# A change to a kernel

A Trainium2 kernel in Tile for eight cores. Each change is traced through the code before it is run; then its result is given, and at the end why.

## The inputs

From the reference program:

~~~python
kernel_name = 'mk_seq_postln_d1_jaxref_r8_e4ae38'
~~~

The reference program's inputs, by name, type and shape, before any split over the cores:

~~~text
L0_attn_hidden_states: bfloat16 [1, 1024, 512]
L0_attn_w_in: bfloat16 [1284, 512]
L0_attn_conv_w: bfloat16 [768, 4]
L0_attn_conv_b: bfloat16 [768]
L0_attn_A_log: bfloat16 [4]
L0_attn_D: bfloat16 [4]
L0_attn_dt_bias: bfloat16 [4]
L0_attn_w_out: bfloat16 [512, 512]
L0_attn_ln1_w: bfloat16 [512]
L0_attn_ln2_w: bfloat16 [512]
L0_attn_gate_w: bfloat16 [1792, 512]
L0_attn_up_w: bfloat16 [1792, 512]
L0_attn_down_w: bfloat16 [512, 1792]
L0_ffn_W_gate: bfloat16 [1376, 512]
L0_ffn_W_up: bfloat16 [1376, 512]
L0_ffn_W_down: bfloat16 [512, 1376]
~~~

## The kernel

This version passes the check below. Lines that stand in the diff are not repeated here, as marked.

~~~python
import numpy as np
from concourse import bass, mybir
AF = mybir.ActivationFunctionType
OP = mybir.AluOpType
BF = mybir.dt.bfloat16
F32 = mybir.dt.float32
ET = mybir.EngineType
EPS = 1e-5
MESH = ("core_a", "core_b", "hbm")
F1, F2 = 1792, 1376
N1, N2 = F1 // 4, F2 // 4
def input_shard_spec():
    rows = (MESH, None)
    quad = (("core_b", "hbm"), "core_a")
    return {
        "L0_attn_gate_w": quad,
        "L0_attn_up_w": quad,
        "L0_attn_down_w": rows,
        "L0_attn_w_out": quad,
        "L0_ffn_W_gate": quad,
        "L0_ffn_W_up": quad,
        "L0_ffn_W_down": rows,
    }
def rank_table():
    tab = np.zeros((8, 128, 64), np.float32)
    for r in range(8):
        t = tab[r, :, :56].reshape(128, 7, 8)
        for j in range(7):
            for k in range(8):
                t[:, j, k] = 1.0 if j < k < r else 0.0
            tab[r, :, 56 + j] = 0.0 if j < r else -30000.0
        tab[r, :, 63] = 1.0 if r else 0.0
    return tab
A1, A2 = 256, 192
B1, B2 = N1 - A1, N2 - A2
def blocks(na, nb):
    out = [(0, i, 128) for i in range(0, 4 * na, 128)]
    return out + [(1, i, min(128, 4 * nb - i)) for i in range(0, 4 * nb, 128)]
BLK1, BLK2 = blocks(A1, B1), blocks(A2, B2)
NA1, NA2 = 4 * A1 // 128, 4 * A2 // 128
GRP1 = [[0, 1, 2, 3], [4, 5, 6, 7], [8, 9, 10, 11], [12, 13]]
GRP2 = [[0, 1, 2], [3, 4, 5], [6, 7, 8], [9, 10]]
def kernel(tc, ins, outs):
    nc = tc.nc
    V, A, G, T = nc.vector, nc.scalar, nc.gpsimd, nc.tensor
    x = ins["L0_attn_hidden_states"][0]
    w_in = ins["L0_attn_w_in"]
    tab_d = nc.inline_tensor(rank_table(), name="rank_tab")
    with tc.sbuf_pool(name="sb", bufs=1) as P, tc.psum_pool(name="ps", bufs=1) as PS, \
            tc.manual_schedule(engines={ET.PE, ET.Activation, ET.DVE, ET.Pool}):
        t = lambda shape, dt, name: P.tile(shape, dt, name=name)
        bank = [PS.tile([128, 512], F32, name=f"bank{i}") for i in range(8)]
        flat = lambda ap: ap.rearrange("p a b -> p (a b)")
        xt = t([128, 512], BF, "xt")
        xh = t([4, 512], BF, "xh")
        wdt = t([4, 512], BF, "wdt")
        wx = t([128, 4, 256], BF, "wx")
        wc = t([128, 4, 512], BF, "wc")
        wz = t([128, 4, 512], BF, "wz")
        cw = t([128, 6, 4], BF, "cw")
        gs_ = t([112, 4, 256], BF, "gs_")
        us_ = t([112, 4, 256], BF, "us_")
        os_ = t([128, 256], BF, "os_")
        ds_ = t([64, F1], BF, "ds_")
        Gs_ = t([86, 4, 256], BF, "Gs_")
        Us_ = t([86, 4, 256], BF, "Us_")
        Ds_ = t([64, F2], BF, "Ds_")
# ... lines 68 to 74 stand in the diff
        col = lambda n: ins[n].rearrange("(k p) -> p k", p=128)
        A.preload_act_table_set("natural_log_exp_and_others")
        apid = nc.scalar.partition_id()
        A.dma_start(out=xt[:], in_=x[bass.ds(apid * 128, 128), :])
        A.dma_start(out=xh[:], in_=x[bass.ds(((apid + 7) % 8) * 128 + 124, 4), :])
        A.dma_start(out=tabt[:], in_=tab_d[bass.ds(apid, 1)].rearrange("o p f -> (o p) f"))
        q = nc.sync
        q.dma_start(out=cw[:], in_=ins["L0_attn_conv_w"].rearrange("(b p) j -> p b j", p=128))
# ... lines 83 to 95 stand in the diff
        halfb = t([128, 128], BF, "halfb")
        Ub = t([128, 128], BF, "Ub")
        Lb = t([128, 128], BF, "Lb")
        Lf = t([128, 128], F32, "Lf")
        idb = t([128, 128], BF, "idb")
        idf = t([128, 128], F32, "idf")
        idh = t([128, 128], BF, "idh")
        eps = t([128, 1], F32, "eps")
        nhalf = t([128, 1], F32, "nhalf")
# ... lines 105 to 124 stand in the diff
        def rows_T(src, n, b):
            q = n // 4
            pt = bank[b][:].bitcast(BF)[:, 0:2 * n].rearrange("p (k f) -> p k f", k=2)
            for j in range(4):
                for k in range(2):
                    T.transpose(pt[:, k, j * q:(j + 1) * q], src[:, j, k * 128:(k + 1) * 128], idb[0:q, 0:q])
            return pt
# ... lines 132 to 138 stand in the diff
        sdB = t([128, 14 - NA1, 64], BF, "sdB")
        sFA = t([128, 4, A2], BF, "sFA")
        sFB = t([128, 4, B2], BF, "sFB")
# ... lines 142 to 148 stand in the diff
        gdB = t([128, 8, 14 - NA1, 64], BF, "gdB")
        gFA = t([128, 4, 8, A2], BF, "gFA")
        gFB = t([128, 4, 8, B2], BF, "gFB")
        gDA = t([128, 8, NA2, 64], BF, "gDA")
        gDB = t([128, 8, 11 - NA2, 64], BF, "gDB")
        SA = t([128, 8, 512], BF, "SA")
        fin = t([128, 512], BF, "fin")
        finA = SA
        junk = t([128, 512], BF, "junk")
        junk2 = t([4, 512], BF, "junk2")
        ss1 = t([128, 2], F32, "ss1")
        r1 = t([128, 2], F32, "r1")
        ln1f = t([128, 4], F32, "ln1f")
        ln2f = t([128, 4], F32, "ln2f")
        cwf = t([128, 6, 4], F32, "cwf")
        diag = t([128, 6, 4, 128], BF, "diag")
        def dg(eng, b, js=range(4)):
            for j in js:
                if eng is V:
                    V.tensor_scalar(out=diag[:, b, j], in0=idh[:], scalar1=cwf[:, b, j:j + 1], scalar2=None, op0=OP.mult)
                elif eng is A:
                    A.mul(out=diag[:, b, j], in_=idh[:], mul=cwf[:, b, j:j + 1])
                else:
                    G.tensor_tensor(out=diag[:, b, j], in0=idh[:], in1=cw[:, b, j:j + 1].to_broadcast([128, 128]), op=OP.mult)
        V.memset(ss1[:], 512.0)
        heat(9)
        V.tensor_copy(out=cwf[:], in_=cw[:])
        dg(V, 2)
        dg(A, 4, (0, 1))
        V.tensor_copy(out=ln1f[:], in_=ln1[:])
        A.activation(out=junk[:], in_=xt[:], func=AF.Square, accum_out=ss1[:, 0:1])
        V.scalar_tensor_tensor(out=junk2[:], in0=xh[:], scalar=1.0, in1=xh[:], op0=OP.mult, op1=OP.mult, accum_out=ss1[0:4, 1:2])
        A.activation(out=r1[:], in_=ss1[:], func=AF.Ln, scale=1.0 / 512, bias=eps[:])
        A.activation(out=r1[:], in_=r1[:], func=AF.Exp, scale=-0.5)
        dg(V, 3, (0, 1))
        xn = t([128, 512], BF, "xn")
        xhn = t([4, 512], BF, "xhn")
        V.tensor_scalar(out=xn[:], in0=xt[:], scalar1=r1[:, 0:1], scalar2=None, op0=OP.mult)
        V.tensor_scalar(out=xhn[:], in0=xh[:], scalar1=r1[0:4, 1:2], scalar2=mask[0:4], op0=OP.mult, op1=OP.mult)
        dg(G, 0)
# ... lines 189 to 194 stand in the diff
        pg = rows_T(gs_, N1, 0)
        heat(2)
        wdtT = t([128, 4, 4], BF, "wdtT")
        A.copy(out=flat(wdtT[:]), in_=wdtp)
        xpa, xpb = (bank[b][:, 0:132].bitcast(BF).rearrange("p (k c) -> p k c", k=2) for b in (2, 6))
        xp = [xpa[:, 0], xpa[:, 1], xpb[:, 0], xpb[:, 1]]
        for k in range(4):
            T.transpose(xp[k][:, 4:132], xn[:, k * 128:(k + 1) * 128], idb[:])
        for k in range(4):
# ... lines 204 to 209 stand in the diff
            A.mul(out=xnT[:, k], in_=xp[k], mul=ln1f[:, k:k + 1])
        dg(V, 3, (2,))
        dtv = t([128, 4], F32, "dtv")
        e1 = t([128, 4], F32, "e1")
        a = t([128, 4], F32, "a")
        eA = t([128, 4], F32, "eA")
        dt = t([128, 4], F32, "dt")
        ahi = t([128, 4], BF, "ahi")
        alo = t([128, 4], BF, "alo")
        u = t([128, 6, 132], BF, "u")
        xbc = t([128, 6, 128], BF, "xbc")
        th = t([128, 6, 128], F32, "th")
        px = bank[4][:, 0:396].rearrange("p (b c) -> p b c", b=3)
        pC = bank[5][:, 0:396].rearrange("p (b c) -> p b c", b=3)
        cx = bank[6][:, 0:256].rearrange("p (b c) -> p b c", b=2)
        cC = bank[7][:].rearrange("p (b c) -> p b c", b=4)
        def proj(dst, w, b, rhs, first):
            for k in range(4):
                T.matmul(dst, lhsT=w[:, k, b * 128:(b + 1) * 128], rhs=rhs[:, k], start=(first and k == 0), stop=(k == 3), skip_group_check=True)
        def conv(dst, b, first):
            T.matmul(dst, lhsT=cb[:, b * 128:(b + 1) * 128], rhs=halfr, start=first, stop=False, skip_group_check=True)
            for j in range(4):
                T.matmul(dst, lhsT=diag[:, b, j], rhs=u[:, b, 1 + j:129 + j], start=False, stop=(j == 3), skip_group_check=True)
        pdt = bank[3][:, 0:4]
        A.activation(out=eA[:], in_=hv[:, 1], func=AF.Exp)
        for k in range(4):
            T.matmul(pdt, lhsT=xnT[:, k, 4:132], rhs=wdtT[:, k], start=(k == 0), stop=(k == 3))
        proj(px[:, 0], wx, 0, xnT, True)
        proj(px[:, 1], wx, 1, xnT, False)
        V.tensor_tensor(out=dtv[:], in0=pdt, in1=hv[:, 0], op=OP.add)
        V.scalar_tensor_tensor(out=e1[:], in0=dtv[:], scalar=-1.0, in1=dtv[:], op0=OP.mult, op1=OP.min)
        A.activation(out=e1[:], in_=e1[:], func=AF.Exp)
        A.activation(out=e1[:], in_=e1[:], func=AF.Ln, bias=1.0)
        A.preload_act_table_set("exp_and_others")
        V.tensor_copy(out=u[:, 0:2], in_=px[:, 0:2])
        V.scalar_tensor_tensor(out=dt[:], in0=dtv[:], scalar=0.0, in1=e1[:], op0=OP.max, op1=OP.add)
        V.scalar_tensor_tensor(out=a[:], in0=dt[:], scalar=-1.0, in1=eA[:], op0=OP.mult, op1=OP.mult)
        for b in range(3):
            proj(pC[:, b], wc, b, xnT, b == 0)
        conv(cx[:, 0], 0, True)
        pde, pae = bank[3][:, 8:12], bank[3][:, 16:20]
        T.matmul(pde, lhsT=Lf[:], rhs=a[:], start=True, stop=True)
        T.matmul(pae, lhsT=onesf[:], rhs=a[:], start=True, stop=True)
        conv(cx[:, 1], 1, False)
        proj(px[:, 2], wc, 3, xnT, True)
        V.tensor_copy(out=ahi[:], in_=a[:])
        V.tensor_tensor(out=alo[:], in0=a[:], in1=ahi[:], op=OP.subtract)
        V.tensor_copy(out=u[:, 2:5], in_=pC)
# ... lines 258 to 297 stand in the diff
        X, Bt = XB[:, 0:128], XB[:, 128:256]
        Xw = t([128, 4, 128], BF, "Xw")
        for h in range(4):
            if h == 3:
                A.mul(out=Xw[:, h], in_=X, mul=dde[:, h:h + 1])
            else:
                V.tensor_scalar(out=Xw[:, h], in0=X, scalar1=dde[:, h:h + 1], scalar2=None, op0=OP.mult)
        A.activation(out=flat(th[:, 2:6]), in_=bank[7][:], func=AF.Tanh)
        pS = [bank[1], bank[4]]
        T.matmul(pS[0][:, 0:256], lhsT=Bt, rhs=flat(Xw[:, 0:2]), start=True, stop=True)
# ... lines 308 to 315 stand in the diff
        T.matmul(pcs[:], lhsT=onesb[:], rhs=flat(UA[:, 1]), start=False, stop=True)
# ... lines 317 to 340 stand in the diff
        for h in range(4):
            V.tensor_tensor(out=gm[:, h], in0=tab3, in1=ae[:, :, h].unsqueeze(1).to_broadcast([128, 7, 8]), op=OP.mult)
        gsum = t([128, 4, 7], F32, "gsum")
# ... lines 344 to 354 stand in the diff
                A.mul(out=CE[:, h, j], in_=CE0[:, h], mul=Gj[:, h, j:j + 1])
# ... lines 356 to 375 stand in the diff
            while m:
                n = min(m, w - f0 % w)
# ... lines 378 to 411 stand in the diff
        V.tensor_tensor(out=hT[:, 0:2], in0=bank[2][:, 0:256].rearrange("p (k f) -> p k f", k=2), in1=ln2[:, 0:2].unsqueeze(2).to_broadcast([128, 2, 128]), op=OP.mult)
        ss2 = t([128, 1], F32, "ss2")
        A.activation(out=junk[:], in_=acc[:], func=AF.Square, accum_out=ss2[:])
        names = []
        def rstd(out, src, scale):
            tmp = t([128, 1], F32, f"rs{len(names)}")
            names.append(0)
            V.tensor_scalar(out=tmp[:], in0=src, scalar1=scale, scalar2=EPS, op0=OP.mult, op1=OP.add)
            G.tensor_tensor(out=out, in0=tmp[:], in1=nhalf[:], op=OP.pow)
        def spread(r, b, name):
            dgr = t([128, 128], F32, name + "d")
            o = t([128, 128], F32, name)
            V.tensor_scalar(out=dgr[:], in0=idf[:], scalar1=r, scalar2=None, op0=OP.mult)
            yield
            T.matmul(bank[b][:, 0:128], lhsT=onesf[:], rhs=dgr[:], start=True, stop=True, skip_group_check=True)
            V.tensor_copy(out=o[:], in_=bank[b][:, 0:128])
            yield o
        def slot(wa, wb, o):
            v = [w[:, o:o + 2].rearrange("p k (a g) f -> p k a (g f)", a=2) for w in (wa, wb)]
            return lambda k, part, f0, m: v[part][:, k % 2, k // 2, f0:f0 + m]
        def glu(raw, nraw, norm, blks, groups, wg, wu, wd, acc, name, first, hooks):
            nb = len(blks)
            pairs = [(0, 1), (3, 4), (6, 7)]
            gts = []
            st = {}
            def down(gi):
                grp, gt = gts[gi]
                for i, f in enumerate(grp):
                    m = blks[f][2]
                    T.matmul(acc, lhsT=gt[0:m, i], rhs=wd(f, m), start=(first and f == 0), stop=(f == nb - 1), skip_group_check=True)
            def mm(gi):
                grp = groups[gi]
                pg, pu = (bank[b] for b in pairs[gi % 3])
                src = raw if gi < nraw else st["norm"]
                for w, pp in ((wg, pg), (wu, pu)):
                    for i, f in enumerate(grp):
                        m = blks[f][2]
                        for k in range(4):
                            T.matmul(pp[0:m, i * 128:(i + 1) * 128], lhsT=w(k, *blks[f]), rhs=src[:, k], start=(i == 0 and k == 0), stop=(k == 3), skip_group_check=True)
            def act(gi):
                grp = groups[gi]
                n = len(grp)
                pg, pu = (bank[b] for b in pairs[gi % 3])
                sg = t([128, 512], BF, f"{name}sg{gi}")
                gt = t([128, 4, 128], BF, f"{name}gt{gi}")
                gf = flat(gt[:])
                m = blks[grp[-1]][2]
                spans = [(0, n, 128)] if m == 128 else [(0, n - 1, 128), (n - 1, n, m)]
                for i0, i1, m in spans:
                    cs = slice(i0 * 128, i1 * 128)
                    if gi < nraw:
                        rB = st["rB"][0:m].unsqueeze(1).to_broadcast([m, i1 - i0, 128])
                        v = lambda ap: ap[0:m, cs].rearrange("p (k f) -> p k f", f=128)
                        gn = t([128, 512], BF, f"{name}gn{gi}")
                        sr = t([128, 512], BF, f"{name}sr{gi}")
                        V.tensor_tensor(out=v(gn), in0=v(pg), in1=rB, op=OP.mult)
                        A.activation(out=sg[0:m, cs], in_=gn[0:m, cs], func=AF.Silu)
                        G.tensor_tensor(out=v(sr), in0=v(sg), in1=rB, op=OP.mult)
                        V.tensor_tensor(out=gf[0:m, cs], in0=pu[0:m, cs], in1=sr[0:m, cs], op=OP.mult)
                    else:
                        A.activation(out=sg[0:m, cs], in_=pg[0:m, cs], func=AF.Silu)
                        V.tensor_tensor(out=gf[0:m, cs], in0=pu[0:m, cs], in1=sg[0:m, cs], op=OP.mult)
# ... lines 474 to 480 stand in the diff
                if gi >= 2:
                    if gi >= 3:
                        down(gi - 3)
                mm(gi)
                if gi in hooks:
                    hooks[gi]()
                if gi >= nraw:
# ... lines 488 to 525 stand in the diff
            r = t([128, 1], F32, name + "r")
            V.bn_stats(out=bs[:], in_=src)
# ... lines 528 to 563 stand in the diff
        with tc.collective(replica_groups=[list(range(8))], shared_outs=[finA[:]], sems=1) as cc:
            cc.remote_dma_broadcast_einops(finA[:], fin[:], remote_sem=cc.sems[0], repeat="R p f -> S p R f")
            cc.wait_inc(cc.sems[0], 16, acquire=[finA[:]])
        nc.sync.dma_start(out=outs[0][0].rearrange("(r p) d -> p r d", p=128), in_=finA[:])
~~~

## The check

Each version is built for the chip and then run in the instruction-level simulator with its race detector on. The run must end, and the outputs must be finite and agree with the reference within bounds. A version can fail by a data race, a semaphore race, a deadlock, NaN or inf, wrong values, a read of memory that it has not written, or a refusal by the build. The simulator fills memory that was never written with NaN and refuses most reads of bytes that still belong to an earlier tile. Tile gives a tile its slot at its first write; tiles of one tag take their slots in the order in which the code first writes them, while other ready work may be reordered; a deadlock over slots is found when the kernel is built.

## Change 1, to the kernel above

~~~diff
--- before.py
+++ after.py
@@ -68,7 +68,7 @@
         Dp_ = t([64, F2], BF, "Dp_")
         ln1 = t([128, 4], BF, "ln1")
         ln2 = t([128, 4], BF, "ln2")
-        cb = t([1, 768], BF, "cb")
+        cb = t([128, 768], BF, "cb")
         hv = t([128, 3, 4], BF, "hv")
         tabt = t([128, 64], F32, "tabt")
         row = lambda n: ins[n].rearrange("(o h) -> o h", o=1)
@@ -83,13 +83,14 @@
         q.dma_start(out=wdt[:], in_=w_in[1280:1284, :])
         q.dma_start_transpose(out=wx[:], in_=w_in[512:768, :])
         q.dma_start(out=gs_[:], in_=ins["L0_attn_gate_w"].rearrange("(j p) d -> p j d", p=112))
-        q.dma_start(out=us_[:], in_=ins["L0_attn_up_w"].rearrange("(j p) d -> p j d", p=112))
         q.dma_start_transpose(out=wc[:], in_=w_in[768:1280, :])
         q.dma_start_transpose(out=wz[:], in_=w_in[0:512, :])
+        q.dma_start(out=us_[:], in_=ins["L0_attn_up_w"].rearrange("(j p) d -> p j d", p=112))
         q.dma_start(out=os_[:], in_=ins["L0_attn_w_out"][:, :])
         q.dma_start(out=ds_[:], in_=ins["L0_attn_down_w"][:, :])
         q.dma_start(out=Gs_[:], in_=ins["L0_ffn_W_gate"].rearrange("(j p) d -> p j d", p=86))
         q.dma_start(out=Us_[:], in_=ins["L0_ffn_W_up"].rearrange("(j p) d -> p j d", p=86))
+        q.dma_start(out=ln2[:], in_=col("L0_attn_ln2_w"))
         q.dma_start(out=Ds_[:], in_=ins["L0_ffn_W_down"][:, :])
         onesb = t([128, 128], BF, "onesb")
         onesf = t([128, 128], F32, "onesf")
@@ -105,20 +106,22 @@
         warm = t([128, 512], BF, "warm")
         V.memset(warm[:], 0.0)
         V.memset(onesf[:], 1.0)
+        V.memset(cb[:], 0.0)
         tri = dict(fill=0.0, base=0)
         G.dma_start(out=ln1[:], in_=col("L0_attn_ln1_w"))
         G.memset(onesb[:], 1.0)
         G.memset(eps[:], EPS)
         G.affine_select(out=idb[:], in_=onesb[:], compare_op=OP.is_equal, pattern=[[-1, 128]], channel_multiplier=1, **tri)
         G.memset(halfb[:], 0.5)
+        G.memset(nhalf[:], -0.5)
         G.affine_select(out=idh[:], in_=halfb[:], compare_op=OP.is_equal, pattern=[[-1, 128]], channel_multiplier=1, **tri)
         G.dma_start(out=hv[:, 0], in_=row("L0_attn_dt_bias").to_broadcast([128, 4]))
         G.dma_start(out=hv[:, 1], in_=row("L0_attn_A_log").to_broadcast([128, 4]))
-        G.dma_start(out=cb[:], in_=row("L0_attn_conv_b"))
+        G.dma_start(out=cb[0:1], in_=row("L0_attn_conv_b"))
         G.affine_select(out=Ub[:], in_=onesb[:], compare_op=OP.is_ge, pattern=[[1, 128]], channel_multiplier=-1, **tri)
         G.affine_select(out=Lf[:], in_=onesf[:], compare_op=OP.is_gt, pattern=[[-1, 128]], channel_multiplier=1, **tri)
         mask = tabt[:, 63:64]
-        halfr = halfb[0:1, :]
+        halfr = halfb[:]
         def heat(n, b=1):
             for _ in range(n):
                 T.matmul(bank[b][:], lhsT=warm[:, 0:128], rhs=warm[:], start=True, stop=True, skip_group_check=True)
@@ -132,7 +135,8 @@
         v4 = lambda ap: ap.rearrange("p (k f) -> p k f", k=4)
         bch = lambda ap: ap.unsqueeze(2).to_broadcast([128, 4, 128])
         rep = lambda ap: ap.unsqueeze(1).to_broadcast([128, 4, 128])
-        s0 = t([128, 264], BF, "s0")
+        s0 = t([128, 8], BF, "s0")
+        sw = t([128, 256], BF, "sw")
         sA = t([128, 4, A1], BF, "sA")
         sB = t([128, 4, B1], BF, "sB")
         sdA = t([128, NA1, 64], BF, "sdA")
@@ -142,7 +146,8 @@
         sDA = t([128, NA2, 64], BF, "sDA")
         sDB = t([128, 11 - NA2, 64], BF, "sDB")
         S = t([128, 512], BF, "S")
-        g0 = t([128, 8, 264], BF, "g0")
+        g0 = t([128, 8, 8], BF, "g0")
+        gw = t([128, 8, 256], BF, "gw")
         gA = t([128, 4, 8, A1], BF, "gA")
         gB = t([128, 4, 8, B1], BF, "gB")
         gdA = t([128, 8, NA1, 64], BF, "gdA")
@@ -189,6 +194,7 @@
         dg(G, 1)
         G.dma_start(out=hv[:, 2], in_=row("L0_attn_D").to_broadcast([128, 4]))
         dg(G, 5)
+        G.memset(sDB[96:128, 10 - NA2], 0.0)
         wdtp = bank[3][:, 256:288].bitcast(BF)[:, 0:16]
         for k in range(4):
             T.transpose(wdtp[:, k * 4:(k + 1) * 4], wdt[:, k * 128:(k + 1) * 128], idb[0:4, 0:4])
@@ -204,6 +210,7 @@
             T.transpose(xp[k][:, 0:4], xhn[:, k * 128:(k + 1) * 128], idb[0:4, 0:4])
         heat(2)
         A.copy(out=sA[:, 0:2], in_=pg[:, :, 0:A1])
+        A.copy(out=sB[:, 0:2], in_=pg[:, :, A1:N1])
         xnT = t([128, 4, 132], BF, "xnT")
         V.tensor_tensor(out=xnT[:, 0:2], in0=xpa, in1=ln1[:, 0:2].unsqueeze(2).to_broadcast([128, 2, 132]), op=OP.mult)
         for k in (2, 3):
@@ -258,40 +265,40 @@
         aend = s0[:, 0:8].bitcast(F32)
         V.tensor_copy(out=aend, in_=pae)
         V.tensor_copy(out=u[:, 5], in_=px[:, 2])
-        po = bank[7][:].bitcast(BF)[:, 0:256]
+        po = bank[0][:].bitcast(BF)[:, 0:256]
         for k in range(2):
             T.transpose(po[:, k * 128:(k + 1) * 128], os_[:, k * 128:(k + 1) * 128], idb[:])
         pu = rows_T(us_, N1, 5)
         dde = t([128, 4], F32, "dde")
         A.activation(out=dde[:], in_=pde, func=AF.Exp)
         A.activation(out=flat(th[:, 0:2]), in_=flat(cx), func=AF.Tanh)
-        A.copy(out=s0[:, 8:264], in_=po)
+        dg(A, 3, (3,))
+        dg(A, 4, (2, 3))
         UA = t([128, 2, 4, 128], BF, "UA")
         V.tensor_tensor(out=dde[:], in0=dde[:], in1=dt[:], op=OP.mult)
-        dg(V, 3, (3,))
-        dg(V, 4, (2, 3))
         V.scalar_tensor_tensor(out=xbc[:, 0:2], in0=th[:, 0:2], scalar=1.0, in1=cx, op0=OP.add, op1=OP.mult)
         xsT, BT, CT = xbc[:, 0], xbc[:, 1], xbc[:, 2:6]
-        G.affine_select(out=Lb[:], in_=onesb[:], compare_op=OP.is_gt, pattern=[[-1, 128]], channel_multiplier=1, **tri)
-        G.affine_select(out=idf[:], in_=onesf[:], compare_op=OP.is_equal, pattern=[[-1, 128]], channel_multiplier=1, **tri)
-        G.memset(nhalf[:], -0.5)
-        G.memset(sDB[96:128, 10 - NA2], 0.0)
-        cm = tc.collective(replica_groups=[list(range(8))], shared_outs=[g0[:], SA[:], gA[:], gB[:], gdA[:], gdB[:]], sems=6)
+        hvD = t([128, 4], F32, "hvD")
+        Did = t([128, 4, 128], BF, "Did")
+        V.tensor_copy(out=hvD[:], in_=hv[:, 2])
+        for h in range(4):
+            V.tensor_scalar(out=Did[:, h], in0=idb[:], scalar1=hvD[:, h:h + 1], scalar2=None, op0=OP.mult)
+        G.tensor_tensor(out=UA[:, 0], in0=rep(Ub[:]), in1=bch(ahi[:]), op=OP.mult)
+        cm = tc.collective(replica_groups=[list(range(8))], shared_outs=[g0[:], gw[:], SA[:], gA[:], gB[:], gdA[:], gdB[:]], sems=7)
         cc = cm.__enter__()
         P2, PR, PK = "R p f -> S p R f", "R p f g -> S p R f g", "R p k f -> S p k R f"
         def send(cc, i, dst, src, pat):
             cc.remote_dma_broadcast_einops(dst[:], src[:], remote_sem=cc.sems[i], repeat=pat)
             cc.wait_inc(cc.sems[i], 16, acquire=[dst[:]])
-        G.tensor_tensor(out=UA[:, 0], in0=rep(Ub[:]), in1=bch(ahi[:]), op=OP.mult)
-        cc.remote_dma_broadcast_einops(g0[:], s0[:], remote_sem=cc.sems[0], repeat=P2)
-        cc.wait_inc(cc.sems[0], 16, acquire=[g0[:]])
+        send(cc, 0, g0, s0, P2)
+        cc.remote_dma_broadcast_einops(gA[:, 0:2], sA[:, 0:2], remote_sem=cc.sems[1], repeat=PK)
         G.tensor_tensor(out=UA[:, 1], in0=rep(Ub[:]), in1=bch(alo[:]), op=OP.mult)
+        G.affine_select(out=Lb[:], in_=onesb[:], compare_op=OP.is_gt, pattern=[[-1, 128]], channel_multiplier=1, **tri)
         pXB = bank[6][:, 256:384].bitcast(BF)
-        for b in (0, 1):
-            conv(cC[:, b], 2 + b, b == 0)
+        conv(cC[:, 0], 2, True)
         T.transpose(pXB[:, 0:128], xsT, idb[:])
         T.transpose(pXB[:, 128:256], BT, idb[:])
-        for b in (2, 3):
+        for b in (1, 2, 3):
             conv(cC[:, b], 2 + b, False)
         XB = t([128, 256], BF, "XB")
         V.tensor_copy(out=XB[:], in_=pXB)
@@ -308,8 +315,7 @@
         T.matmul(pS[1][:, 0:256], lhsT=Bt, rhs=flat(Xw[:, 2:4]), start=True, stop=True)
         V.tensor_copy(out=S[:, 0:256], in_=pS[0][:, 0:256])
         A.copy(out=S[:, 256:512], in_=pS[1][:, 0:256])
-        cc.remote_dma_broadcast_einops(SA[:], S[:], remote_sem=cc.sems[1], repeat=P2)
-        cc.wait_inc(cc.sems[1], 16, acquire=[SA[:]])
+        send(cc, 2, SA, S, P2)
         mdt = t([128, 4, 128], BF, "mdt")
         pcs = bank[2]
         T.matmul(pcs[:], lhsT=onesb[:], rhs=flat(UA[:, 0]), start=True, stop=False)
@@ -317,24 +323,18 @@
         pD = bank[3]
         T.matmul(pD[:], lhsT=Lb[:], rhs=flat(UA[:, 0]), start=True, stop=False)
         T.matmul(pD[:], lhsT=Lb[:], rhs=flat(UA[:, 1]), start=False, stop=True)
-        eD = t([128, 4, 128], BF, "eD")
-        ecs = t([128, 4, 128], BF, "ecs")
-        V.scalar_tensor_tensor(out=CT, in0=th[:, 2:6], scalar=1.0, in1=cC, op0=OP.add, op1=OP.mult)
-        A.copy(out=sA[:, 2:4], in_=pu[:, :, 0:A1])
-        send(cc, 2, gA, sA, PK)
-        A.activation(out=flat(ecs[:]), in_=pcs[:], func=AF.Exp)
-        hvD = t([128, 4], F32, "hvD")
-        Did = t([128, 4, 128], BF, "Did")
-        V.tensor_copy(out=hvD[:], in_=hv[:, 2])
-        for h in range(4):
-            V.tensor_scalar(out=Did[:, h], in0=idb[:], scalar1=hvD[:, h:h + 1], scalar2=None, op0=OP.mult)
         pz = bank[1]
         for b in range(4):
             proj(pz[:, b * 128:(b + 1) * 128], wz, b, xnT[:, :, 4:132], b == 0)
         pA = bank[6]
         T.matmul(pA[:], lhsT=BT, rhs=flat(CT), start=True, stop=True)
-        CE0 = t([128, 4, 128], BF, "CE0")
-        V.tensor_tensor(out=CE0[:], in0=CT, in1=ecs[:], op=OP.mult)
+        eD = t([128, 4, 128], BF, "eD")
+        ecs = t([128, 4, 128], BF, "ecs")
+        A.activation(out=flat(ecs[:]), in_=pcs[:], func=AF.Exp)
+        A.copy(out=sw[:], in_=po)
+        A.activation(out=flat(eD[:]), in_=pD[:], func=AF.Exp)
+        G.tensor_tensor(out=mdt[:], in0=rep(Ub[:]), in1=bch(dt[:]), op=OP.mult)
+        send(cc, 3, gw, sw, P2)
         gm = t([128, 4, 7, 8], F32, "gm")
         tab3 = tabt[:, 0:56].rearrange("p (j k) -> p j k", j=7)
         ae = g0[:, :, 0:8].bitcast(F32)
@@ -344,11 +344,11 @@
         V.tensor_reduce(out=gsum[:], in_=gm[:], axis=mybir.AxisListType.X, op=OP.add)
         V.tensor_tensor(out=gsum[:], in0=gsum[:], in1=tabt[:, 56:63].unsqueeze(1).to_broadcast([128, 4, 7]), op=OP.add)
         Gj = t([128, 4, 7], F32, "Gj")
-        A.activation(out=flat(eD[:]), in_=pD[:], func=AF.Exp)
+        V.scalar_tensor_tensor(out=CT, in0=th[:, 2:6], scalar=1.0, in1=cC, op0=OP.add, op1=OP.mult)
+        CE0 = t([128, 4, 128], BF, "CE0")
+        V.tensor_tensor(out=CE0[:], in0=CT, in1=ecs[:], op=OP.mult)
         A.activation(out=Gj[:], in_=gsum[:], func=AF.Exp)
-        A.preload_act_table_set("silu_and_others")
-        G.dma_start(out=ln2[:], in_=col("L0_attn_ln2_w"))
-        G.tensor_tensor(out=mdt[:], in0=rep(Ub[:]), in1=bch(dt[:]), op=OP.mult)
+        A.copy(out=sA[:, 2:4], in_=pu[:, :, 0:A1])
         CE = t([128, 4, 7, 128], BF, "CE")
         def ce(eng, h, j):
             if eng is A:
@@ -356,20 +356,24 @@
             else:
                 V.tensor_scalar(out=CE[:, h, j], in0=CE0[:, h], scalar1=Gj[:, h, j:j + 1], scalar2=None, op0=OP.mult)
         G.tensor_tensor(out=CE[:, 3], in0=CE0[:, 3].unsqueeze(1).to_broadcast([128, 7, 128]), in1=Gj[:, 3].unsqueeze(2).to_broadcast([128, 7, 128]), op=OP.mult)
+        cc.remote_dma_broadcast_einops(gA[:, 2:4], sA[:, 2:4], remote_sem=cc.sems[1], repeat=PK)
+        cc.wait_inc(cc.sems[1], 32, acquire=[gA[:]])
         for j in range(7):
             ce(V, 0, j)
             ce(V, 1, j)
-            ce(V if j < 3 else A, 2, j)
+            ce(V if j < 2 else A, 2, j)
+        A.preload_act_table_set("silu_and_others")
         ldt = t([128, 4, 128], BF, "ldt")
         V.tensor_tensor(out=ldt[:], in0=eD[:], in1=mdt[:], op=OP.mult)
         att = t([128, 512], BF, "att")
         V.tensor_tensor(out=att[:], in0=pA[:], in1=flat(ldt[:]), op=OP.mult)
         sz = t([128, 512], BF, "sz")
         A.activation(out=sz[:], in_=pz[:], func=AF.Silu)
-        A.copy(out=sB[:, 0:2], in_=pg[:, :, A1:N1])
         A.copy(out=sB[:, 2:4], in_=pu[:, :, A1:N1])
-        send(cc, 3, gB, sB, PK)
-        V.tensor_copy(out=ln2f[:], in_=ln2[:])
+        Dv = Ds_[:].rearrange("p (g f) -> p g f", g=4)
+        G.tensor_copy(out=Dp_[:, 0:4 * A2].rearrange("p (g f) -> p g f", g=4), in_=Dv[:, :, 0:A2])
+        G.tensor_copy(out=Dp_[:, 4 * A2:].rearrange("p (g f) -> p g f", g=4), in_=Dv[:, :, A2:N2])
+        send(cc, 4, gB, sB, PK)
         pd = bank[4][:].bitcast(BF)[:, 0:14 * 64].rearrange("p (f o) -> p f o", o=64)
         for i, (part, f0, m) in enumerate(BLK1):
             base, w = ((0, A1), (A1, B1))[part]
@@ -378,34 +382,42 @@
                 c0 = f0 // w * N1 + base + f0 % w
                 T.transpose(pd[128 - m:128 - m + n, i], ds_[:, c0:c0 + n], idb[0:64, 0:64])
                 f0, m = f0 + n, m - n
+        pG = rows_T(Gs_, N2, 0)
+        pU = rows_T(Us_, N2, 2)
+        heat(3, 3)
         pY = bank[7]
-        T.matmul(pY[:], lhsT=X, rhs=flat(Did[:]), start=True, stop=False, skip_group_check=True)
-        T.matmul(pY[:], lhsT=X, rhs=att[:], start=False, stop=False, skip_group_check=True)
         for j in range(7):
             for h in range(4):
-                T.matmul(pY[:, h * 128:(h + 1) * 128], lhsT=SA[:, j, h * 128:(h + 1) * 128], rhs=CE[:, h, j], start=False, stop=(j == 6), skip_group_check=True)
+                T.matmul(pY[:, h * 128:(h + 1) * 128], lhsT=SA[:, j, h * 128:(h + 1) * 128], rhs=CE[:, h, j], start=(j == 0 and h == 0), stop=False, skip_group_check=True)
+        T.matmul(pY[:], lhsT=X, rhs=flat(Did[:]), start=False, stop=False, skip_group_check=True)
+        T.matmul(pY[:], lhsT=X, rhs=att[:], start=False, stop=True, skip_group_check=True)
+        V.tensor_copy(out=ln2f[:], in_=ln2[:])
+        V.tensor_copy(out=sdA[:], in_=pd[:, 0:NA1])
+        V.tensor_copy(out=sdB[:], in_=pd[:, NA1:14])
+        send(cc, 5, gdA, sdA, PR)
+        send(cc, 6, gdB, sdB, PR)
+        cm.__exit__(None, None, None)
+        V.tensor_copy(out=sFA[:, 0:2], in_=pG[:, :, 0:A2])
+        V.tensor_copy(out=sFB[:, 0:2], in_=pG[:, :, A2:N2])
+        A.copy(out=sFA[:, 2:4], in_=pU[:, :, 0:A2])
+        A.copy(out=sFB[:, 2:4], in_=pU[:, :, A2:N2])
+        pDd = bank[6][:].bitcast(BF)[:, 0:11 * 64].rearrange("p (f o) -> p f o", o=64)
+        for i, (part, f0, m) in enumerate(BLK2):
+            f0 += part * 4 * A2
+            T.transpose(pDd[0:m, i], Dp_[:, f0:f0 + m], idb[0:64, 0:64])
         yT = t([128, 4, 128], BF, "yT")
         V.tensor_tensor(out=flat(yT[:]), in0=pY[:], in1=sz[:], op=OP.mult)
-        V.tensor_copy(out=sdA[:], in_=pd[:, 0:NA1])
-        A.copy(out=sdB[:], in_=pd[:, NA1:14])
-        send(cc, 4, gdA, sdA, PR)
-        send(cc, 5, gdB, sdB, PR)
-        cm.__exit__(None, None, None)
-        Dv = Ds_[:].rearrange("p (g f) -> p g f", g=4)
-        G.tensor_copy(out=Dp_[:, 0:4 * A2].rearrange("p (g f) -> p g f", g=4), in_=Dv[:, :, 0:A2])
-        G.tensor_copy(out=Dp_[:, 4 * A2:].rearrange("p (g f) -> p g f", g=4), in_=Dv[:, :, A2:N2])
-        wo = lambda h, g: g0[:, 4 * (h // 2) + g, 8 + (h % 2) * 128:136 + (h % 2) * 128]
+        wo = lambda h, g: gw[:, 4 * (h // 2) + g, (h % 2) * 128:128 + (h % 2) * 128]
         phT = [bank[2 if k < 2 else 3][:, (k % 2) * 128:(k % 2) * 128 + 128] for k in range(4)]
         acc = bank[5]
         for k in range(4):
             T.matmul(phT[k], lhsT=xt[:, k * 128:(k + 1) * 128], rhs=idb[:], start=(k % 2 == 0), stop=False, skip_group_check=True)
         T.matmul(acc[:], lhsT=idb[:], rhs=xt[:], start=True, stop=False, skip_group_check=True)
-        heat(2, 0)
         for k in (2, 3, 0, 1):
             for h in range(4):
                 T.matmul(phT[k], lhsT=wo(h, k), rhs=yT[:, h], start=False, stop=(h == 3), skip_group_check=True)
         for h in range(4):
-            T.matmul(acc[:], lhsT=yT[:, h], rhs=g0[:, 4 * (h // 2):4 * (h // 2) + 4, 8 + (h % 2) * 128:136 + (h % 2) * 128], start=False, stop=(h == 3), skip_group_check=True)
+            T.matmul(acc[:], lhsT=yT[:, h], rhs=gw[:, 4 * (h // 2):4 * (h // 2) + 4, (h % 2) * 128:128 + (h % 2) * 128], start=False, stop=(h == 3), skip_group_check=True)
         hT = t([128, 4, 128], BF, "hT")
         for k in (2, 3):
             A.mul(out=hT[:, k], in_=phT[k], mul=ln2f[:, k:k + 1])
@@ -474,7 +486,9 @@
                 gts.append((grp, gt))
             ng = len(groups)
             for gi in range(ng):
-                if gi == nraw:
+                if gi == nraw and nraw == 0:
+                    st["norm"] = raw
+                elif gi == nraw:
                     st.update(norm())
                     for g in range(nraw):
                         act(g)
@@ -488,38 +502,31 @@
                     act(gi)
             for gi in range(max(0, ng - 3), ng):
                 down(gi)
+        G.affine_select(out=idf[:], in_=onesf[:], compare_op=OP.is_equal, pattern=[[-1, 128]], channel_multiplier=1, **tri)
         r2 = t([128, 1], F32, "r2")
         rstd(r2[:], ss2[:], 1.0 / 512)
-        sp = spread(r2[:, 0:1], 2, "rB2")
-        next(sp)
+        sp = spread(r2[:, 0:1], 7, "rB2")
+        sB2 = []
         def norm2():
-            rB = next(sp)
+            rB = sB2[0]
             h2T = t([128, 4, 128], BF, "h2T")
             V.tensor_tensor(out=h2T[:], in0=hT[:], in1=rep(rB[:]), op=OP.mult)
             T.matmul(acc[:], lhsT=idb[:], rhs=xt[:], start=False, stop=False, skip_group_check=True)
             return dict(rB=rB, norm=h2T)
-        def shards_GU():
-            pG = rows_T(Gs_, N2, 2)
-            V.tensor_copy(out=sFA[:, 0:2], in_=pG[:, :, 0:A2])
-            V.tensor_copy(out=sFB[:, 0:2], in_=pG[:, :, A2:N2])
-            pU = rows_T(Us_, N2, 2)
-            A.copy(out=sFA[:, 2:4], in_=pU[:, :, 0:A2])
-            A.copy(out=sFB[:, 2:4], in_=pU[:, :, A2:N2])
-        def shards_D():
-            pDd = bank[2][:].bitcast(BF)[:, 0:11 * 64].rearrange("p (f o) -> p f o", o=64)
-            for i, (part, f0, m) in enumerate(BLK2):
-                f0 += part * 4 * A2
-                T.transpose(pDd[0:m, i], Dp_[:, f0:f0 + m], idb[0:64, 0:64])
+        def spread2():
+            next(sp)
+            sB2.append(next(sp))
+        def open2():
             A.copy(out=sDA[:], in_=pDd[:, 0:NA2])
             A.copy(out=sDB[:, 0:10 - NA2], in_=pDd[:, NA2:10])
             A.copy(out=sDB[0:96, 10 - NA2], in_=pDd[0:96, 10])
-            with tc.collective(replica_groups=[list(range(8))], shared_outs=[gFA[:], gDA[:], gFB[:], gDB[:]], sems=4) as c2:
-                send(c2, 0, gFA, sFA, PK)
-                send(c2, 1, gDA, sDA, PR)
-                send(c2, 2, gFB, sFB, PK)
-                send(c2, 3, gDB, sDB, PR)
         glu(hT, 2, norm2, BLK1, GRP1, slot(gA, gB, 0), slot(gA, gB, 2),
-            lambda f, m: (gdA[0:m, :, f, :] if f < NA1 else gdB[0:m, :, f - NA1, :]), acc[:], "m", False, {0: shards_GU, 1: shards_D})
+            lambda f, m: (gdA[0:m, :, f, :] if f < NA1 else gdB[0:m, :, f - NA1, :]), acc[:], "m", False, {0: spread2, 1: open2})
+        with tc.collective(replica_groups=[list(range(8))], shared_outs=[gFA[:], gDA[:], gFB[:], gDB[:]], sems=4) as c2:
+            send(c2, 0, gFA, sFA, PK)
+            send(c2, 1, gDA, sDA, PR)
+            send(c2, 2, gFB, sFB, PK)
+            send(c2, 3, gDB, sDB, PR)
         def stats(src, name):
             bs = t([128, 6], F32, name + "bs")
             mv = t([128, 2], F32, name + "mv")
@@ -528,36 +535,26 @@
             V.bn_aggr(out=mv[:], in_=bs[:])
             return mv, r
         mv, r = stats(acc[:], "lnA")
-        c = t([128, 512], BF, "c")
-        V.tensor_scalar(out=c[:], in0=acc[:], scalar1=mv[:, 0:1], scalar2=None, op0=OP.subtract)
         rstd(r[:], mv[:, 1:2], 1.0)
-        nmr = t([128, 1], F32, "nmr")
-        pcT = bank[2][:, 0:256].bitcast(BF)
-        for k in range(4):
-            T.transpose(pcT[:, k * 128:(k + 1) * 128], c[:, k * 128:(k + 1) * 128], idb[:])
-        cT = t([128, 4, 128], BF, "cT")
-        V.tensor_copy(out=flat(cT[:])[:, 0:256], in_=pcT[:, 0:256])
-        A.copy(out=flat(cT[:])[:, 256:512], in_=pcT[:, 256:512])
-        V.scalar_tensor_tensor(out=nmr[:], in0=mv[:, 0:1], scalar=-1.0, in1=r[:], op0=OP.mult, op1=OP.mult)
-        sp1 = spread(r[:, 0:1], 2, "rB1")
-        next(sp1)
         y1 = t([128, 512], F32, "y1")
         y1h = t([128, 512], BF, "y1h")
         y1l = t([128, 512], BF, "y1l")
-        def norm1():
-            rB = next(sp1)
-            y1T = t([128, 4, 128], BF, "y1T")
-            V.tensor_tensor(out=y1T[:], in0=cT[:], in1=rep(rB[:]), op=OP.mult)
-            A.activation(out=y1[:], in_=acc[:], func=AF.Identity, scale=r[:, 0:1], bias=nmr[:])
-            return dict(rB=rB, norm=y1T)
+        heat(4, 6)
+        V.tensor_scalar(out=y1h[:], in0=acc[:], scalar1=mv[:, 0:1], scalar2=r[:, 0:1], op0=OP.subtract, op1=OP.mult)
+        py = [bank[6][:, 0:128].bitcast(BF), bank[7][:, 0:128].bitcast(BF)]
+        for k in range(4):
+            T.transpose(py[k // 2][:, k % 2 * 128:k % 2 * 128 + 128], y1h[:, k * 128:(k + 1) * 128], idb[:])
+        y1T = t([128, 4, 128], BF, "y1T")
+        V.tensor_copy(out=flat(y1T[:, 0:2]), in_=py[0])
+        A.copy(out=flat(y1T[:, 2:4]), in_=py[1])
+        V.tensor_scalar(out=y1[:], in0=acc[:], scalar1=mv[:, 0:1], scalar2=r[:, 0:1], op0=OP.subtract, op1=OP.mult)
+        G.tensor_tensor(out=y1l[:], in0=y1[:], in1=y1h[:], op=OP.subtract)
+        heat(4, 6)
         def inject():
-            G.tensor_copy(out=y1h[:], in_=y1[:])
-            G.tensor_tensor(out=y1l[:], in0=y1[:], in1=y1h[:], op=OP.subtract)
-        def inject2():
             T.matmul(bank[2][:], lhsT=idb[:], rhs=y1h[:], start=True, stop=False, skip_group_check=True)
             T.matmul(bank[2][:], lhsT=idb[:], rhs=y1l[:], start=False, stop=False, skip_group_check=True)
-        glu(cT, 1, norm1, BLK2, GRP2, slot(gFA, gFB, 0), slot(gFA, gFB, 2),
-            lambda f, m: (gDA[0:m, :, f, :] if f < NA2 else gDB[0:m, :, f - NA2, :]), bank[2][:], "f", False, {1: inject, 2: inject2})
+        glu(y1T, 0, None, BLK2, GRP2, slot(gFA, gFB, 0), slot(gFA, gFB, 2),
+            lambda f, m: (gDA[0:m, :, f, :] if f < NA2 else gDB[0:m, :, f - NA2, :]), bank[2][:], "f", False, {1: inject})
         mv2, rf = stats(bank[2][:], "lnB")
         rstd(rf[:], mv2[:, 1:2], 1.0)
         V.tensor_scalar(out=fin[:], in0=bank[2][:], scalar1=mv2[:, 0:1], scalar2=rf[:, 0:1], op0=OP.subtract, op1=OP.mult)
~~~

### Trace

1. Hunks in diff order.
- `cb` grows from [1,768] to [128,768].
- The `us_` load moves behind `wc` and `wz`; `ln2` loads on sync instead of gpsimd.
- `V.memset(cb[:], 0.0)` is added, the bias DMA goes to `cb[0:1]`, `halfr` becomes all 128 rows, and the `nhalf` memset moves up.
- `s0`/`g0` shrink to 8 columns; `sw` [128,256] and `gw` [128,8,256] are new.
- The pad memset of `sDB` moves up; `sB[:, 0:2]` is copied early from `pg`.
- `po` moves from bank 7 to bank 0; `dg` for block 3 (j=3) and block 4 (j=2,3) moves from V to A; `Did` and `UA[:,0]` move up; the collective gets 7 semaphores; `gA` is sent in two halves on `sems[1]`; conv order changes.
- `S` goes out on `sems[2]`; the `CT` product, `ecs`, `eD`, `CE0` and `mdt` move; `sw` is sent on `sems[3]`.
- `Dp_` copies move up; `gB` uses `sems[4]`.
- `pG`, `pU`, `pDd` use banks 0, 2, 6; the pY sum is reordered; `gdA`/`gdB` use sems 5 and 6.
- `glu` accepts nraw 0; hooks change; the second collective moves after the first glu; the norm between the glus is rebuilt on `y1h`.

2. Does the wider bias matmul still give half the bias? Row 0 of `cb` holds the bias and rows 1 to 127 hold zero from the memset; `halfr` is 0.5 everywhere. The K=128 sum is 0.5*bias. Memset and DMA both write row 0 in program order, an overlap that Tile tracks. `conv` then passes lhsT [128,128] and rhs [128,128]. Closed.

3. Does `po` in bank 0 destroy `pg`? `pg` fills bf16 columns 0..895 and `po` writes columns 0..255. Readers of `pg` are `A.copy(out=sA[:, 0:2], in_=pg[:, :, 0:A1])` and the new `A.copy(out=sB[:, 0:2], in_=pg[:, :, A1:N1])`, both written earlier. The old late read of `pg` is removed. `po` itself is read by `A.copy(out=sw[:], in_=po)` before `rows_T(Gs_, N2, 0)` reuses bank 0. Closed.

4. Can the two sends on `sems[1]` meet a wait too early? The first half has no wait of its own; the only wait is `wait_inc(cc.sems[1], 32, ...)`, after the second send. Two increments of 16 make 32, so the value is met only when both are complete. The second source, `sA[:, 2:4]`, is copied from `pu` before that send, and the first send reads only `sA[:, 0:2]`. Semaphore indices run 0..6 for `sems=7`. Closed.

5. Conv inputs: `dg(A, 3, (3,))` and `dg(A, 4, (2, 3))` complete blocks 3 and 4; with V's (0,1) and (2,) and A's (0,1), all four taps exist. `conv(cC[:, 0], 2, True)` clears bank 7's bits, and b = 1, 2, 3 overwrite disjoint columns and then add. This closes.

6. Moved `CT`. The name is `xbc[:, 2:6]`, from `xsT, BT, CT = xbc[:, 0], xbc[:, 1], xbc[:, 2:6]`. Who writes those bytes? The only other write to `xbc` is `V.scalar_tensor_tensor(out=xbc[:, 0:2], ...)`, which covers blocks 0 and 1. Blocks 2 to 5 come only from `V.scalar_tensor_tensor(out=CT, in0=th[:, 2:6], scalar=1.0, in1=cC, ...)`.
In the passing version that line stands ahead of `pz`. After the change it is deleted there and stands after the `gsum` additions and `Gj`'s creation.
The first reader is `T.matmul(pA[:], lhsT=BT, rhs=flat(CT), start=True, stop=True)`, an unchanged line directly after the `pz` projections. In the new text the order is: pz, pA matmul, `ecs`, `sw`, `eD`, `mdt`, the send of `gw`, `gm`, `gsum`, and only then the write of `CT`.

7. Could scheduling put the write first? Dependencies are recorded in program order, so the matmul reading `xbc[:, 2:6]` is followed by a write, which makes the write wait for the read. PE and DVE are also in the `manual_schedule` list. Nothing makes the matmul wait for the later product.
Numbers: `xbc` is [128,6,128] bf16; columns 0..255 are written, 256..767 are not. The matmul streams exactly those 512 columns as its moving operand. `xbc` has its own name in a one-buffer pool and no loop brings an earlier trip's values. All 512 columns are therefore unwritten at the read, on every core. `CE0` stands after the product and is unaffected; `pA` feeds `att` and thus pY.

8. pY order: `start=(j == 0 and h == 0)` clears the bits of all of bank 7 over its quadrants; the Trainium skill's PSUM page says a later matmul without the flag overwrites where the bit is clear. So h=1..3 at j=0 overwrite, j=1..6 add, and the two X matmuls add. That sum is sound by itself.

9. Banks 2 and 3: `pU` in bank 2 is read by A into `sFA[:, 2:4]` and `sFB[:, 2:4]`, before `phT` begins there with k=0. In bank 3, `heat(3, 3)` follows the exp of `pD`. k=2 starts bank 3 with a clear and k=3 overwrites. `pDd` in bank 6 follows the read of `pA` by `att` and is read in `open2`, before group 2 takes pair (6,7).
`sB2` is filled by hook 0, ahead of `norm2` at gi=2. `spread2` writes bank 7, whose pY reader is past. These close.

10. Final norm: with nraw 0 the branch sets `st["norm"] = raw`; `norm` as None is never called. Hook 1 runs `inject`, whose start=True opens bank 2 before `down(0)` at gi=3. This closes.

11. Weighing: the send, bank and accumulation changes close. The moved `CT` product leaves the `pA` matmul reading 512 never-written bf16 columns on every schedule. It is the earliest fault and a certain one. Those bytes hold the NaN fill, so a NaN report is the near alternative, but the event is a read of memory never written. The forecast is failure as such a read.

Verdict before the run: it reads memory that it has not written, or goes out of bounds (chance of passing: 3 in 100).

### Result

The version read memory that it had not written, or went out of bounds.

~~~text
concourse.bass_interp.WorkerFailure: Worker process crashed during simulation: 2 (exit code 1), 4 (exit code 1), 5 (exit code 1), 6 (exit code 1), 7 (exit code 1), 8 (exit code 1)
Worker 2 raised RuntimeError: Attempt to read data for sbuf tensor xbc_290 (id: 81) accessed memory that's uninitialized
(The other workers' errors are in this exception's `raised`, and on stderr.)
~~~

## Trying a fix

Steps 6 and 7 found it: `xbc_290` in the message is the `xbc` whose blocks 2 to 5 the `pA` matmul streams as `CT`. The matmul must follow the product; moving the matmul keeps the change's new VectorE order.

~~~diff
--- before.py
+++ after.py
@@ -328,5 +328,4 @@
             proj(pz[:, b * 128:(b + 1) * 128], wz, b, xnT[:, :, 4:132], b == 0)
         pA = bank[6]
-        T.matmul(pA[:], lhsT=BT, rhs=flat(CT), start=True, stop=True)
         eD = t([128, 4, 128], BF, "eD")
         ecs = t([128, 4, 128], BF, "ecs")
@@ -346,4 +345,5 @@
         Gj = t([128, 4, 7], F32, "Gj")
         V.scalar_tensor_tensor(out=CT, in0=th[:, 2:6], scalar=1.0, in1=cC, op0=OP.add, op1=OP.mult)
+        T.matmul(pA[:], lhsT=BT, rhs=flat(CT), start=True, stop=True)
         CE0 = t([128, 4, 128], BF, "CE0")
         V.tensor_tensor(out=CE0[:], in0=CT, in1=ecs[:], op=OP.mult)
~~~

The matmul now waits for all 512 columns of `CT`, and `att` still reads `pA` after it. TensorE's later work now follows the arrival of `g0`, but no send that fills `g0` depends on that work, so no cycle appears. Bank 6 has no new user in between, and no space is added. The main risk is a fault that the stopped run hid, perhaps in the split send on `sems[1]` or the rebuilt norm. Chance of passing: 86 in 100.

The patched version passed the check.

The patched version passed, so the run confirms that no read of unwritten `xbc` bytes remains; it was not run on a chip. The patch cures the fault. It gives up issuing the `pA` matmul, and the TensorE work behind it, ahead of the `g0` arrival that `gm` needs. Moving the `CT` product back above the matmul would also order them, but would undo that line of the change.

## Why change 1 failed

Tile takes dependencies from the traced order, so a write traced after a read waits for the read, and the read does not wait for that write; the rule comes from Tile's tracking and the order of the code. Before the change the product stood ahead of the `pz` projections, and so ahead of its reader.

A chip would be harmed: with no order from product to matmul, it would multiply whatever those SBUF bytes held, and `att` and `pY` would be wrong (not run).

The trace in hindsight. The forecast was right, and for the real cause. Steps 6 and 7 decided it: the first asked who writes the bytes behind `CT`, the second which way the dependency points. Both hold.

The result confirms the read. The patched version's pass bears out, in the simulator and taken together, what steps 2 to 5 and 8 to 10 closed; no run tested those hunks one by one.

To carry over. When a product is moved later past other lines in a Tile kernel, search every alias of its output (here `CT` for `xbc[:, 2:6]`) for a reader that stayed behind, since the traced order makes such a reader run first.
